# A change to a kernel

A Trainium2 kernel in raw Bass. Each change is traced through the code before it is run; then its result is given, and at the end why.

## The inputs

From the reference program:

~~~python
kernel_name = 'mk_gnn_preln_d1_gnn_r8_6d8190'
_drawn_inputs = setup_inputs
def setup_inputs(seed: int=0):
    np.random.seed(seed)
    _w = jnp.asarray
    def _rec_inputs():
        import jax
        import jax.numpy as jnp
        _gk = jax.random.key(seed)
        x = -0.0006008 + 1.001 * jax.random.normal(jax.random.fold_in(_gk, 1), (6250, 256), jnp.float32)
        _s = jax.random.randint(jax.random.fold_in(_gk, 2), (50000,), 0, 6250, jnp.int32)
        _d = jax.random.randint(jax.random.fold_in(_gk, 3), (50000,), 0, 6250, jnp.int32)
        _loop = jnp.arange(6250, dtype=jnp.int32)
        src = jnp.concatenate([_s, _d, _loop])
        dst = jnp.concatenate([_d, _s, _loop])
        _o = jnp.argsort(dst, stable=True)
        src = src[_o]
        dst = dst[_o]
        edge_attr_256 = -0.000128692 + 0.999872 * jax.random.normal(jax.random.fold_in(_gk, 12), (106250, 256), jnp.float32)
        return (x, src, dst, edge_attr_256)
    x, src, dst, edge_attr_256 = _rec_inputs()
    def _L0_gnn_setup():
        import jax, jax.numpy as jnp
        import numpy as np
        N_NODES = 1250
        N_EDGES = 20000
        D_IN = 256
        D_EDGE = 256
        D_HID = 256
        D_OUT = 256
        key = jax.random.key(seed)
        ks = jax.random.split(key, 12)
        s = 1.0 / np.sqrt(D_IN)
        se = 1.0 / np.sqrt(D_EDGE)
        sh = 1.0 / np.sqrt(D_HID)
        return {'nfeat': jax.random.normal(ks[0], (N_NODES, D_IN), dtype=jnp.float32), 'efeat': jax.random.normal(ks[1], (N_EDGES, D_EDGE), dtype=jnp.float32), 'src': jax.random.randint(ks[2], (N_EDGES,), 0, N_NODES, dtype=jnp.int32), 'dst': jax.random.randint(ks[3], (N_EDGES,), 0, N_NODES, dtype=jnp.int32), 'Wq': jax.random.uniform(ks[4], (D_IN, D_HID), jnp.float32, -s, s), 'bq': jax.random.uniform(ks[5], (D_HID,), jnp.float32, -s, s), 'Wk': jax.random.uniform(ks[6], (D_IN, D_HID), jnp.float32, -s, s), 'bk': jax.random.uniform(ks[7], (D_HID,), jnp.float32, -s, s), 'We': jax.random.uniform(ks[8], (D_EDGE, D_HID), jnp.float32, -se, se), 'be': jax.random.uniform(ks[9], (D_HID,), jnp.float32, -se, se), 'Wr': jax.random.uniform(ks[10], (D_HID, D_OUT), jnp.float32, -sh, sh), 'br': jax.random.uniform(ks[11], (D_OUT,), jnp.float32, -sh, sh)}
    _L0_gnn_all = _L0_gnn_setup()
    _L0_gnn_in = {k: v for k, v in _L0_gnn_all.items() if k in ('Wq', 'bq', 'Wk', 'bk', 'We', 'be', 'Wr', 'br')}
    del _L0_gnn_all
    return {'x': x, 'src': src, 'dst': dst, 'edge_attr_256': edge_attr_256, 'L0_gnn_Wq': _L0_gnn_in['Wq'], 'L0_gnn_bq': _L0_gnn_in['bq'], 'L0_gnn_Wk': _L0_gnn_in['Wk'], 'L0_gnn_bk': _L0_gnn_in['bk'], 'L0_gnn_We': _L0_gnn_in['We'], 'L0_gnn_be': _L0_gnn_in['be'], 'L0_gnn_Wr': _L0_gnn_in['Wr'], 'L0_gnn_br': _L0_gnn_in['br']}
def setup_inputs(seed=0):
    import zlib
    import numpy as np
    out = dict(_drawn_inputs(seed))
    spreads = {}
    factors = {'L0_gnn_br': 6.673}
    for name, (base, spread) in spreads.items():
        noise = np.random.default_rng([zlib.crc32(name.encode()), seed]).standard_normal(out[name].shape)
        drawn = base * np.exp(spread * noise) if base else spread * noise
        out[name] = jnp.asarray(drawn.astype(out[name].dtype))
    for name, factor in factors.items():
        out[name] = (out[name] * factor).astype(out[name].dtype)
    return out
~~~

## The kernel

This version passes the check below. Parts that the changes do not touch are left out, as marked.

~~~python
import numpy as np
import concourse.bass as bass
from concourse import mybir
from contextlib import ExitStack
LANES = 128
NODES = 6250
EDGES = 106250
D = 256
HALVES = D // LANES
BLOCKS = 52
ROWS = BLOCKS * LANES
TILES = 4
GROUP = TILES * LANES
GROUPS = -(-EDGES // GROUP)
UNROLL = 4
# ... lines 16 to 18 left out
WIN = 48
PASSES = -(-NODES // WIN)
NO_NODE = -1
FAR = 1 << 20
EPS = 1e-5
NODE_BLOCKS = 50
NODE_PAIRS = NODE_BLOCKS // 2
# ... lines 26 to 42 stand in the diff
TAIL = tuple(range(OUT_BODIES, -(-NODES // LANES)))
OUT_SPAN = (OUT_LAG - 2) * LANES
assert BODIES % 2 == 0 and Q_BODIES % 2 == 0 and BLOCKS == BODIES and (PASSES - 1) * WIN >= OUT_BODIES * LANES and len(TAIL) < NRING
assert NODE_BLOCKS * LANES >= PASSES * WIN and Q_BODIES + 2 < BODIES
assert GROUPS % UNROLL == 0 and GROUPS % CHUNKS == 0 and PASSES * WIN <= ROWS
def gnn_program(nc, x, dst_groups, dst_lanes, src_lanes, edges, Wq, bq, Wk, bk, We, be, Wr, br, out):
# ... lines 49 to 55 left out
    x_blocks = x.rearrange("(b p) d -> b p d", p=LANES)
# ... lines 57 to 60 left out
    with ctx:
# ... lines 62 to 65 left out
        def sem(name):
            return ctx.enter_context(nc.semaphore(name))
        ident = sb("ident", [LANES, LANES], F32)
        window_cols = sb("window_cols", [LANES, PASSES * WIN], I16)
# ... lines 70 to 73 left out
        src_idx = sb("src_idx", [LANES, GROUPS, TILES], I32)
        dst_idx = sb("dst_idx", [LANES, GROUPS, TILES], I32)
        rel_idx = sb("rel_idx", [LANES, GROUPS, TILES], F32)
# ... lines 77 to 84 left out
        before = sb("before", [LANES, 1], F32)
# ... lines 86 to 88 left out
        win_f = sb("win_f", [LANES, GROUPS], F32)
        win_tab = sb("win_tab", [LANES, GROUPS], I32)
        more_passes = sb("more_passes", [LANES, 1], I32)
        w_hi = sb("w_hi", [LANES, HALVES, 2 * D], F32R)
        w_lo = sb("w_lo", [LANES, HALVES, 2 * D], F32R)
        we_hi = sb("we_hi", [LANES, HALVES, D], F32R)
        we_lo = sb("we_lo", [LANES, HALVES, D], F32R)
        wr_hi = sb("wr_hi", [LANES, HALVES, D], F32R)
        wr_lo = sb("wr_lo", [LANES, HALVES, D], F32R)
        bq_hi = sb("bq_hi", [1, D], F32R)
        bq_lo = sb("bq_lo", [1, D], F32R)
        br_rows = sb("br_rows", [LANES, D], F32R)
        br_high = sb("br_high", [BR_LO + 1, D], F32R)
# ... lines 102 to 110 stand in the diff
        ft = sb("ft", [LANES, HALVES, ROWS], F32)
        edge = sb("edge", [LANES, 4, HALVES, GROUP], F32)
        edge_hi = sb("edge_hi", [LANES, 2, HALVES, GROUP], F32R)
# ... lines 114 to 116 left out
        q_win = sb("q_win", [2 * WIN + 2, 4, D], F32R)
# ... lines 118 to 122 left out
        m_lo = sb("m_lo", [LANES, 2, TILES * D], F32R)
        x_all = ft[:].rearrange("p h r -> p (h r)").rearrange("p (b d) -> p b d", d=D)
        out_x = pre[:, 0].rearrange("p (s d) -> p s d", d=D)
        result = pre[:, 1].rearrange("p (s d) -> p s d", d=D)
        k_out = k_rows[:, 0:2].rearrange("p s t d -> p (s t d)").rearrange("p (v n) -> p v n", n=2 * D)
        q_parts = m_hi[:].rearrange("p s (b d) -> p b s d", d=D)
        dst_g = pre[0:GPART, 0, :].bitcast(I32).rearrange("p (c e) -> p c e", c=CHUNKS)
        dst_f = pre[0:GPART, 1, :].rearrange("p (c e) -> p c e", c=CHUNKS)
        w_raw = k_rows[:, 2].rearrange("p t d -> p (t d)").rearrange("p (h n) -> p h n", h=HALVES)
        we_raw = k_rows[:, 3, 0:HALVES]
        wr_raw = k_rows[:, 3, HALVES:2 * HALVES]
        sum_rows = sb("sum_rows", [LANES, 2, D], F32)
        bias_raw = sb("bias_raw", [1, 3, D], F32)
# ... lines 136 to 143 stand in the diff
        p_tail = p_edge[:].rearrange("p s (v n) -> p (s v) n", v=2)
        p_sum = pb("p_sum", [LANES, 2, 512])
        p_turn = pb("p_turn", [LANES, 2, 512])
        p_res = p_turn[:, 1, 0:D]
        p_next = p_sum[:, 1, 0:D]
        p_first = p_edge[:].rearrange("p s (v n) -> p s v n", v=2)[:, :, :, 0:D]
        s_dst = sem("dst_loaded")
        s_lanes = sem("lanes_loaded")
        s_wk = sem("k_weights_loaded")
        s_wload = sem("q_weights_and_biases_loaded")
        s_brload = sem("output_bias_loaded")
        s_eload = sem("edge_weights_loaded")
# ... lines 156 to 158 left out
        s_prep = sem("prep_step")
# ... lines 160 to 162 left out
        s_wsplit = sem("node_weights_split")
        s_esplit = sem("edge_weights_split")
        s_zero = sem("zeroed")
        s_const = sem("constants_ready")
        s_later = sem("later_constants_ready")
        s_rsplit = sem("output_weights_split")
        s_blank = sem("bias_operands_blank")
        s_x = [sem(f"x_loaded_{c}") for c in range(len(NORM_PARTS))]
        s_bias = sem("bias_rows_added")
        s_bhi = sem("bias_hi_ready")
        s_blo = sem("bias_lo_ready")
        s_bqrow = sem("bias_rows_in_q_windows")
        s_norm = sem("layernorm_step")
# ... lines 176 to 185 stand in the diff
        s_kp = sem("k_product_done")
        s_qp = sem("q_product_done")
        s_kcopy = sem("k_copied")
        s_qhi = sem("q_hi_ready")
        s_qlo = sem("q_lo_ready")
        s_kstore = [sem(f"k_table_stored_{v}") for v in range(NRING)]
        s_qfirst = sem("first_q_stored")
        s_xq = sem("q_x_loaded")
        s_hq = sem("q_h_ready")
# ... lines 195 to 233 left out
        def after(eng, semaphore, n):
            if isinstance(n, int) and n < 0:
                return
            eng.wait_ge(semaphore, n + 1)
        def k_stored(eng, i):
            if i < 0:
                return
            eng.wait_ge(s_kstore[i % NRING], 16 * (i // NRING + 1))
# ... lines 242 to 261 left out
        def out_block(it):
            return (it + OUT_BODIES) % BODIES
        block = ctx.enter_context(nc.Block())
# ... lines 265 to 272 stand in the diff
            load_x(1)
            sp.dma_start(dst_g[:], dst_groups.rearrange("(p c) e -> p c e", c=CHUNKS)).then_inc(s_dst, 16)
            for c in range(2, len(NORM_PARTS)):
                load_x(c)
            load_weight(Wq, w_raw[:, :, D:2 * D], s_wload)
            for n, b_ap in enumerate((bq, bk, be)):
                sp.dma_start(bias_raw[:, n, :], b_ap.rearrange("(a n) -> a n", a=1)).then_inc(s_wload, 16)
            sp.wait_ge(s_blank_sums, 1)
            for row in (0, BR_LO):
                sp.dma_start(br_raw[row:row + 1, :], br.rearrange("(a n) -> a n", a=1)).then_inc(s_brload, 16)
            load_weight(We, we_raw[:], s_eload)
# ... lines 284 to 295 stand in the diff
            def load_edge(it, u):
                body, slot, n, _, gb = visit(it, u)
                after(sp, s_ehi, n - 4)
                after(sp, s_elo, n - 4)
                g = gb * UNROLL + slot
                src = edges[g] if isinstance(g, int) else edges[bass.ds(g, 1)].rearrange("a p h e -> (a p) h e")
# ... lines 302 to 322 stand in the diff
                body, slot, n, _, gb = visit(it, u)
                after(sp, s_pick, n - 4)
                g = gb * UNROLL + slot
                sp.dma_start(rel_row[:, slot, :], rel_table[bass.ds(g, 1), :].to_broadcast([2 * WIN, GROUP]))\
# ... lines 327 to 336 left out
            def load_next_x(it):
                source = one_block(x_blocks, it + FIRST_Q)
                after(sp, s_hq, it - 1)
                sp.dma_start(xq, source).then_inc(s_xq, 16)
            def store_next_q(it):
                if isinstance(it, int):
                    target = q_blocks[:, it + FIRST_Q].rearrange("s p d -> p s d")
                else:
                    target = q_blocks[:, bass.ds(it + FIRST_Q, 1)].rearrange("s a p d -> (a p) s d")
                after(sp, s_qnhi, it)
                after(sp, s_qnlo, it)
                sp.dma_start(target.bitcast(F32), q_next.bitcast(F32)).then_inc(s_qnext, 16)
# ... lines 349 to 365 stand in the diff
                sp.dma_start(out_x[:, 1 + t, :], x_blocks[b]).then_inc(s_xtail, 16)
            def load_out_x(it):
                source = one_block(x_blocks, out_block(it))
# ... lines 369 to 418 left out
        def _(pool):
            linked = [0]
            def link(ins):
                linked[0] += 1
                ins.then_inc(s_norm, 1)
                pool.wait_ge(s_norm, linked[0])
            nc.gpsimd.memset(ident[:], 0.0).then_inc(s_zero, 1)
            nc.gpsimd.iota(lane_raw[:], pattern=[[WIN, PASSES]], base=0, channel_multiplier=1,
                           allow_small_or_imprecise_dtypes=True).then_inc(s_const, 1)
            nc.gpsimd.iota(lane_id[:], pattern=[[0, 1]], base=0, channel_multiplier=1,
                           allow_small_or_imprecise_dtypes=True).then_inc(s_const, 1)
# ... lines 430 to 455 stand in the diff
                pool.wait_ge(s_blank, 2)
                for row in (0, BR_LO):
                    nc.gpsimd.memset(bias_lanes[row:row + 1, :].bitcast(F32), 1.0).then_inc(s_blank, 1)
# ... lines 459 to 477 stand in the diff
                _, slot, n, _, _ = visit(it, u)
                after(pool, s_idx, n)
# ... lines 480 to 499 left out
        def _(act):
            def deviation(part):
                act.wait_ge(s_var, part + 1)
                nc.scalar.activation(norm_of(root, part), norm_of(var, part), ACT.Sqrt).then_inc(s_root, 1)
            act.dma_start(w_raw[:, :, 0:D], Wk.rearrange("(h p) n -> p h n", p=LANES)).then_inc(s_wk, 16)
            act.wait_ge(s_const, 3)
# ... lines 506 to 547 stand in the diff
                nc.scalar.copy(idx[:, slot, :], src_idx[:, bass.ds(gb * UNROLL + slot, 1), :]
                               .rearrange("p a t -> p (a t)")).then_inc(s_idx, 1)
            def edge_high(it, u):
                body, slot, n, _, _ = visit(it, u)
# ... lines 552 to 557 stand in the diff
                after(act, s_prod, n - 2)
                after(act, s_pick, n - 1)
                act.sem_inc(s_go_act, 1)
                nc.scalar.activation(gap[:], rel_row[:, slot, :], ACT.Abs, scale=-1.0,
                                     bias=lane_node[:, bass.ds(ps, 1)]).then_inc(s_gap, 1)
# ... lines 563 to 576 left out
            def ft_high(it):
# ... lines 578 to 581 left out
                nc.scalar.activation(hT_hi[:, 0, :].rearrange("p (h n) -> p h n", h=HALVES),
                                     ft[:, :, block_cols], ACT.Copy).then_inc(s_fhi, 1)
            def next_h(it):
# ... lines 585 to 592 stand in the diff
                nc.scalar.activation(hT_hi[:, 1, :], p_next, ACT.Copy).then_inc(s_hqhi, 1)
            def next_q_high(it):
# ... lines 595 to 597 left out
                nc.scalar.activation(q_next[:, 0, :], p_next, ACT.Copy).then_inc(s_qnhi, 1)
            def steps(it, first=False, last=False, q=False):
                for u in range(UNROLL):
# ... lines 601 to 611 left out
                    if not (last and u + 2 >= UNROLL):
                        make_pick(it, u + 2)
                    if not (first and u < 1):
# ... lines 615 to 637 stand in the diff
            steps(0, first=True, q=True)
            with act.Fori(1, Q_BODIES) as it:
                steps(it, q=True)
            with act.Fori(Q_BODIES, bodies - 1) as it:
# ... lines 642 to 644 left out
            act.wait_ge(s_ft, bodies * UNROLL)
            for t, b in enumerate(TAIL):
                nc.scalar.activation(hT_hi[:, 1 + t, :].rearrange("p (h n) -> p h n", h=HALVES),
                                     ft[:, :, b * LANES:(b + 1) * LANES], ACT.Copy).then_inc(s_fhi, 1)
        @block.vector
        def _(dve):
            linked = [0]
            def link(ins):
                linked[0] += 1
# ... lines 654 to 675 stand in the diff
                link(nc.vector.tensor_tensor(spans[:], ranges[:, 1, :], ranges[:, 0, :], ALU.subtract))
# ... lines 677 to 682 stand in the diff
                link(nc.vector.tensor_scalar(before[:], before[:], float(Q_SPAN), None, ALU.is_le))
                link(nc.vector.tensor_tensor(in_order[:], in_order[:], before[:], ALU.mult))
                link(nc.vector.tensor_scalar(narrow[:], span[:], float(WIN - 1), None, ALU.is_le))
                link(nc.vector.tensor_tensor(narrow[:], narrow[:], in_order[:], ALU.mult))
            def window_starts():
                nc.vector.tensor_scalar(win_f[:], ranges[:, 0, :], float(NODES - WIN), narrow[:],
                                        ALU.min, ALU.mult).then_inc(s_prep, 1)
                nc.vector.tensor_scalar(win_g[:], low_g[:], float(NODES - WIN), narrow[0:GPART, :],
                                        ALU.min, ALU.mult).then_inc(s_prep, 1)
                nc.vector.tensor_scalar(more_passes[:], narrow[:], float(1 - PASSES), float(PASSES - 1),
                                        ALU.mult, ALU.add).then_inc(s_prep, 1)
                nc.vector.tensor_scalar(lane_wrap[:], lane_id[:], float(WIN), float(WIN), ALU.is_ge, ALU.mult)\
                    .then_inc(s_prep, 1)
            def group_nodes(c):
                dve.wait_ge(s_prep, SPAN_STEPS + 4)
                nc.vector.tensor_scalar(rel_g[:, c, :], dst_g[:, c, :], win_g[:, c:c + 1], None,
                                        ALU.subtract).then_inc(s_prep, 1)
            def window_table():
                nc.vector.tensor_copy(win_tab[:], win_f[:]).then_inc(s_prep, 1)
                nc.vector.tensor_scalar(lane_node[:], lane_raw[:], lane_wrap[:], None, ALU.subtract)\
                    .then_inc(s_prep, 1)
                dve.wait_ge(s_prep, PREP_STEPS)
# ... lines 705 to 762 stand in the diff
                nc.vector.tensor_tensor(edge_lo[:, slot % 2], edge[:, slot], edge_hi[:, slot % 2].bitcast(F32),
                                        ALU.subtract).then_inc(s_elo, 1)
# ... lines 765 to 820 left out
            def steps(it, first=False, last=False, q=False):
                for u in range(UNROLL):
# ... lines 823 to 838 left out
                        next_q_low(it)
                    if u == 2:
# ... lines 841 to 859 stand in the diff
            bodies = passes_of(dve)
            steps(0, first=True, q=True)
            with dve.Fori(1, Q_BODIES) as it:
# ... lines 863 to 881 left out
        def _(pe):
            def split_product(target, a_hi, a_lo, b_hi, b_lo, start=True, stop=True):
                for h in range(HALVES):
                    for n, (a, b) in enumerate(((a_hi, b_hi), (a_hi, b_lo), (a_lo, b_hi))):
                        ins = nc.tensor.matmul(target, a(h), b[:, h, :], start=(start and h == 0 and n == 0),
                                               stop=(stop and h == HALVES - 1 and n == 2))
                return ins
            wk_hi, wk_lo = w_hi[:, :, 0:D], w_lo[:, :, 0:D]
# ... lines 890 to 897 stand in the diff
                        ins = nc.tensor.transpose(p_turn[:, i % 2, j * D + h * LANES:j * D + (h + 1) * LANES],
                                                  hn[:, (2 * i + j) % NRING, h * LANES:(h + 1) * LANES], ident[:])
                ins.then_inc(s_hT, 1)
# ... lines 901 to 925 stand in the diff
            def edge_product(it, u):
                body, slot, n, _, _ = visit(it, u)
# ... lines 928 to 1049 left out
~~~

## The check

Each version is built for the chip and then run in the instruction-level simulator with its race detector on. The run must end, and the outputs must be finite and agree with the reference within bounds. A version can fail by a data race, a semaphore race, a deadlock, NaN or inf, wrong values, a read of memory that it has not written, or a refusal by the build. The simulator fills memory that was never written with NaN and refuses most reads of bytes that still belong to an earlier tile.

## Change 1, to the kernel above

~~~diff
--- before.py
+++ after.py
@@ -26,17 +26,19 @@
 FIRST_PAIRS = 2
 PAIR_ORDER = tuple(range(FIRST_PAIRS, NODE_PAIRS)) + tuple(range(FIRST_PAIRS))
 BLOCK_ORDER = tuple(2 * v + i for v in PAIR_ORDER for i in range(2))
-NORM_PARTS = ((4, 8), (8, 16), (16, 28), (28, 40), (40, NODE_BLOCKS), (0, 4))
-NORM_ENDS = tuple(sum(e - s for s, e in NORM_PARTS[:c + 1]) for c in range(len(NORM_PARTS)))
+NORM_PARTS = ((0, 4), (4, 8), (8, 16), (16, 28), (28, 40), (40, NODE_BLOCKS))
+FIRST_PAIR = tuple(a // 2 for a, _ in NORM_PARTS)
 NRING = 4
 FIRST_Q = NRING
 Q_BODIES = NODE_BLOCKS - FIRST_Q
 Q_SPAN = 2 * LANES - WIN
 CLEARS = 10
 BR_LO = 32
-NORM_STEPS = (None, 0, 3, 8, 12, 13)
-STATS_AHEAD = 12
-STATS_PER_PAIR = (4, 4, 4) + (3,) * 22
+STATS_AHEAD = 8
+STATS_PER_PAIR = 4
+LANE_COPIES = 22
+POOL_TAKES_BOTH = (8, 10, 12, 14, 16, 18, 20)
+CLEAR_FROM = 6
 LEAD = 2
 OUT_LAG = 6
 OUT_BODIES = BODIES - OUT_LAG
@@ -102,9 +104,11 @@
         bias_lanes = sb("bias_lanes", [LANES, LANES], F32R)
         stats = sb("stats", [LANES, BLOCKS, 6], F32)
         norm = sb("norm", [LANES, 6, BLOCKS], F32)
-        mean2, diff, var, root, rstd, shift = (norm[:, i, :] for i in range(6))
+        minus_mean, diff, var, root, rstd, shift = (norm[:, i, :] for i in range(6))
         def norm_of(a, part):
             return a[:, NORM_PARTS[part][0]:NORM_PARTS[part][1]]
+        def at(a, k):
+            return a[:, k:k + 1]
         hn = sb("hn", [LANES, NRING, D], F32)
         hT_hi = sb("hT_hi", [LANES, NRING, D], F32R)
         hT_lo = sb("hT_lo", [LANES, NRING, D], F32R)
@@ -136,8 +140,11 @@
         br_raw = sum_rows[:, 0, :]
         xq, hq = hn[:, 0, :], hn[:, 1, :]
         q_next = hn[:, 2:4, :].bitcast(F32R)
-        hT2_hi = hT_hi[:].rearrange("p (a b) d -> p a (b d)", a=2)
-        hT2_lo = hT_lo[:].rearrange("p (a b) d -> p a (b d)", a=2)
+        def pair_ring(own, more):
+            own = own[:].rearrange("p (a b) d -> p a (b d)", a=2)
+            more = more.rearrange("p (a n) -> p a n", a=2)
+            return (own[:, 0], own[:, 1], more[:, 0], more[:, 1])
+        pair_hi, pair_lo = pair_ring(hT_hi, m_lo[:, 0]), pair_ring(hT_lo, m_lo[:, 1])
         body_base, ahead = win_f, spans
         gap = rel_g[0:2 * WIN, 0, :]
         p_edge = pb("p_edge", [LANES, 2, TILES * D])
@@ -176,10 +183,13 @@
         s_var = sem("variance_ready")
         s_root = sem("deviation_ready")
         s_inv = sem("reciprocal_ready")
-        s_shift = sem("scale_and_shift_ready")
+        s_mean = sem("means_ready")
+        s_rstd = sem("rstd_ready")
+        s_shift = sem("shift_ready")
         s_stats = sem("row_statistics_ready")
         s_cleared = sem("ft_cleared")
-        s_hn = sem("hn_ready")
+        s_hn0 = sem("hn_of_first_blocks_ready")
+        s_hn1 = sem("hn_of_second_blocks_ready")
         s_hT = sem("h_transposed")
         s_hhi = sem("hT_hi_ready")
         s_hlo = sem("hT_lo_ready")
@@ -265,8 +275,11 @@
         @block.sync
         def _(sp):
             def load_x(c):
-                blocks = slice(*NORM_PARTS[c])
-                sp.dma_start(x_all[:, blocks, :], x_blocks[blocks].rearrange("b p d -> p b d")).then_inc(s_x[c], 16)
+                first, end = NORM_PARTS[c]
+                for b0, b1 in ((first + FIRST_Q, min(end + FIRST_Q, NODE_BLOCKS)), (0, end - Q_BODIES)):
+                    if b0 < b1:
+                        sp.dma_start(x_all[:, b0:b1, :], x_blocks[b0:b1].rearrange("b p d -> p b d"))\
+                            .then_inc(s_x[c], 16)
             def load_weight(w_ap, dst, loaded):
                 sp.dma_start(dst, w_ap.rearrange("(h p) n -> p h n", p=LANES)).then_inc(loaded, 16)
             load_x(0)
@@ -284,12 +297,12 @@
             load_weight(Wr, wr_raw[:], s_eload)
             def store_k(i):
                 v = PAIR_ORDER[i]
-                after(sp, s_kcopy, i)
+                after(sp, s_kcopy, 2 * i + 1)
                 sp.dma_start(k_blocks[2 * v:2 * v + 2].rearrange("b p d -> p b d"),
                              k_out[:, i % NRING, :].rearrange("p (b d) -> p b d", d=D)).then_inc(s_kstore[i % NRING], 16)
             def store_first_q(v):
-                after(sp, s_qhi, v)
-                after(sp, s_qlo, v)
+                after(sp, s_qhi, 2 * v + 1)
+                after(sp, s_qlo, 2 * v + 1)
                 for b in (2 * v, 2 * v + 1):
                     sp.dma_start(q_blocks[:, b].rearrange("s p d -> p s d").bitcast(F32),
                                  q_parts[:, b].bitcast(F32)).then_inc(s_qfirst, 16)
@@ -302,21 +315,27 @@
                 sp.dma_start(edge[:, slot], src).then_inc(s_edge[slot], 16)
             for i in range(NODE_PAIRS):
                 store_k(i)
-                if i == 13:
+                if i == 14:
                     sp.wait_ge(s_prep, 4)
                     sp.dma_start(range_table[0].rearrange("(p c) -> p c", c=CHUNKS), low_g[:]).then_inc(s_range, 16)
                     sp.dma_start(range_table[1].rearrange("(p c) -> p c", c=CHUNKS), top_g[:]).then_inc(s_range, 16)
-                if i == 9:
+                if i == 8:
                     sp.dma_start(dst_idx[:], dst_lanes).then_inc(s_lanes, 16)
-                if i == 15:
+                if i == 10:
+                    sp.dma_start(src_idx[:], src_lanes).then_inc(s_lanes, 16)
+                if i == 16:
                     sp.wait_ge(s_range, 32)
                     sp.dma_start(ranges[:], range_table.unsqueeze(0).to_broadcast([LANES, 2, GROUPS]))\
                         .then_inc(s_ranges, 16)
-                if i == 11:
-                    sp.dma_start(src_idx[:], src_lanes).then_inc(s_lanes, 16)
-                if i in (12, 14, 16, 18):
-                    load_edge(0, (12, 14, 16, 18).index(i))
+                if i in (11, 13, 15, 17):
+                    load_edge(0, (11, 13, 15, 17).index(i))
                 if i == 21:
+                    sp.wait_ge(s_blo, 2)
+                    for n, part in enumerate((bq_hi, bq_lo)):
+                        sp.dma_start(q_win[2 * WIN + n:2 * WIN + n + 1, :, :].bitcast(F32),
+                                     part[:].bitcast(F32).unsqueeze(1).to_broadcast([1, UNROLL, D]))\
+                            .then_inc(s_bqrow, 16)
+                if i == 23:
                     sp.wait_ge(s_prep, PREP_STEPS - 2)
                     sp.dma_start(rel_table.rearrange("(p c) e -> p c e", c=CHUNKS), rel_g[:]).then_inc(s_rel, 16)
             def load_row(it, u):
@@ -349,17 +368,13 @@
             sp.wait_ge(s_rel, 16)
             for u in range(UNROLL):
                 load_row(0, u)
-            sp.wait_ge(s_blo, 2)
-            for n, part in enumerate((bq_hi, bq_lo)):
-                sp.dma_start(q_win[2 * WIN + n:2 * WIN + n + 1, :, :].bitcast(F32),
-                             part[:].bitcast(F32).unsqueeze(1).to_broadcast([1, UNROLL, D])).then_inc(s_bqrow, 16)
             for v in range(FIRST_PAIRS):
                 store_first_q(v)
             bodies = passes_of(sp)
             sp.wait_ge(s_qfirst, 16 * FIRST_Q)
             for u in range(UNROLL):
                 load_window(0, u)
-            sp.wait_ge(s_hn, NODE_BLOCKS)
+            sp.wait_ge(s_hT, NODE_PAIRS)
             load_next_x(0)
             sp.wait_ge(s_prep, PREP_STEPS)
             for t, b in enumerate(TAIL):
@@ -430,26 +445,37 @@
             pool.wait_ge(s_zero, 1)
             nc.gpsimd.affine_select(out=ident[:], in_=ident[:], compare_op=ALU.not_equal, fill=1.0, base=0,
                                     pattern=[[-1, LANES]], channel_multiplier=1).then_inc(s_const, 1)
+            nc.gpsimd.iota(window_cols[:], pattern=[[1, PASSES * WIN]], base=0, channel_multiplier=0,
+                           allow_small_or_imprecise_dtypes=True).then_inc(s_later, 1)
+            def mean(part):
+                blocks = slice(*NORM_PARTS[part])
+                m = norm_of(minus_mean, part)
+                pool.wait_ge(s_stats, NORM_PARTS[part][1])
+                link(nc.gpsimd.tensor_tensor(m, stats[:, blocks, 1], stats[:, blocks, 4], ALU.add))
+                nc.gpsimd.tensor_scalar(m, m, -0.5, None, ALU.mult).then_inc(s_mean, 1)
             def variance(part):
                 blocks = slice(*NORM_PARTS[part])
-                m, d, v = (norm_of(a, part) for a in (mean2, diff, var))
-                pool.wait_ge(s_stats, NORM_ENDS[part])
-                link(nc.gpsimd.tensor_tensor(m, stats[:, blocks, 1], stats[:, blocks, 4], ALU.add))
+                d, v = (norm_of(a, part) for a in (diff, var))
                 link(nc.gpsimd.tensor_tensor(d, stats[:, blocks, 1], stats[:, blocks, 4], ALU.subtract))
                 link(nc.gpsimd.tensor_tensor(d, d, d, ALU.mult))
                 link(nc.gpsimd.tensor_scalar(d, d, D / 4.0, None, ALU.mult))
                 link(nc.gpsimd.tensor_tensor(v, stats[:, blocks, 2], stats[:, blocks, 5], ALU.add))
                 link(nc.gpsimd.tensor_tensor(v, d, v, ALU.add))
                 nc.gpsimd.tensor_scalar(v, v, 1.0 / D, EPS, ALU.mult, ALU.add).then_inc(s_var, 1)
-            def scale_and_shift(part):
-                m, d, v, r, t = (norm_of(a, part) for a in (mean2, diff, var, rstd, shift))
+            def refine(part):
+                d, v, r = (norm_of(a, part) for a in (diff, var, rstd))
+                pool.wait_ge(s_var, part + 1)
                 pool.wait_ge(s_inv, part + 1)
                 link(nc.gpsimd.tensor_tensor(d, r, r, ALU.mult))
                 link(nc.gpsimd.tensor_tensor(d, d, v, ALU.mult))
                 link(nc.gpsimd.tensor_scalar(d, d, -0.5, 1.5, ALU.mult, ALU.add))
-                link(nc.gpsimd.tensor_tensor(r, r, d, ALU.mult))
-                link(nc.gpsimd.tensor_tensor(t, m, r, ALU.mult))
-                nc.gpsimd.tensor_scalar(t, t, -0.5, None, ALU.mult).then_inc(s_shift, 1)
+                nc.gpsimd.tensor_tensor(r, r, d, ALU.mult).then_inc(s_rstd, 1)
+            def centre(i, j):
+                k = 2 * i + j
+                pool.wait_ge(s_mean, max(p for p, f in enumerate(FIRST_PAIR) if f <= i) + 1)
+                after(pool, s_hT, i - 2)
+                nc.gpsimd.tensor_scalar(hn[:, k % NRING, :], x_all[:, BLOCK_ORDER[k], :], at(minus_mean, k), 0.0,
+                                        ALU.add, ALU.max).then_inc((s_hn0, s_hn1)[j], 1)
             def later_constants():
                 nc.gpsimd.memset(bias_lanes[:].bitcast(F32), 0.0).then_inc(s_blank, 1)
                 nc.gpsimd.memset(br_rows[:].bitcast(F32), 0.0).then_inc(s_blank, 1)
@@ -459,19 +485,40 @@
                     pool.wait_ge(s_blank, 3 if row == 0 else 4)
                 nc.gpsimd.iota(body_base[:], pattern=[[LANES, BODIES], [0, UNROLL]], base=0, channel_multiplier=0,
                                allow_small_or_imprecise_dtypes=True).then_inc(s_later, 1)
-                nc.gpsimd.iota(window_cols[:], pattern=[[1, PASSES * WIN]], base=0, channel_multiplier=0,
-                               allow_small_or_imprecise_dtypes=True).then_inc(s_later, 1)
-            for part in range(len(NORM_PARTS)):
-                variance(part)
-                scale_and_shift(part)
-                if part == 2:
-                    later_constants()
             clear_blocks = [slice(c * BLOCKS // CLEARS, (c + 1) * BLOCKS // CLEARS) for c in range(CLEARS)]
             ready_at = [max([BLOCK_ORDER.index(b) + 1 for b in range(c.start, min(c.stop, NODE_BLOCKS))], default=0)
                         for c in clear_blocks]
-            for c in sorted(range(CLEARS), key=lambda c: ready_at[c]):
-                pool.wait_ge(s_hn, ready_at[c])
+            clears = sorted(range(CLEARS), key=lambda c: ready_at[c])
+            def clear(c):
+                pool.wait_ge(s_hn0, (ready_at[c] + 1) // 2)
+                pool.wait_ge(s_hn1, ready_at[c] // 2)
                 nc.gpsimd.memset(x_all[:, clear_blocks[c], :], 0.0).then_inc(s_cleared, 1)
+            for i in range(NODE_PAIRS):
+                if i in FIRST_PAIR:
+                    mean(FIRST_PAIR.index(i))
+                centre(i, 0)
+                if i in POOL_TAKES_BOTH:
+                    pool.wait_ge(s_hn1, i)
+                    centre(i, 1)
+                if i - 2 in FIRST_PAIR:
+                    refine(FIRST_PAIR.index(i - 2))
+                if i == 1:
+                    variance(0)
+                elif i > 0 and i in FIRST_PAIR:
+                    variance(FIRST_PAIR.index(i))
+                if i == 7:
+                    later_constants()
+                if i >= CLEAR_FROM:
+                    while clears and ready_at[clears[0]] <= 2 * i - 2:
+                        clear(clears.pop(0))
+            pool.wait_ge(s_mean, len(NORM_PARTS))
+            pool.wait_ge(s_rstd, len(NORM_PARTS))
+            nc.gpsimd.tensor_tensor(shift[:, 0:NODE_BLOCKS], minus_mean[:, 0:NODE_BLOCKS], rstd[:, 0:NODE_BLOCKS],
+                                    ALU.mult).then_inc(s_shift, 1)
+            for c in clears:
+                clear(c)
+            for v in range(NODE_PAIRS - NRING, NODE_PAIRS):
+                k_stored(pool, v)
             for v in range(NODE_PAIRS - NRING, NODE_PAIRS):
                 k_stored(pool, v)
             def gather(it, u):
@@ -506,42 +553,30 @@
             nc.scalar.activation(table_of[:], ident[:, 0:1], ACT.Sqrt).then_inc(s_table, 1)
             act.wait_ge(s_wk, 16)
             nc.scalar.activation(w_hi[:, :, 0:D], w_raw[:, :, 0:D], ACT.Copy).then_inc(s_wsplit, 1)
-            deviation(0)
-            def make_h(i):
-                b = 2 * PAIR_ORDER[i]
-                starts = [s for s, _ in NORM_PARTS]
-                if b in starts:
-                    act.wait_ge(s_shift, starts.index(b) + 1)
+            def centre(i):
+                k = 2 * i + 1
+                act.wait_ge(s_mean, max(p for p, f in enumerate(FIRST_PAIR) if f <= i) + 1)
                 after(act, s_hT, i - 2)
-                for j in range(2):
-                    nc.scalar.activation(hn[:, (2 * i + j) % NRING, :], x_all[:, b + j, :], ACT.Relu,
-                                         bias=shift[:, b + j:b + j + 1], scale=rstd[:, b + j:b + j + 1])\
-                        .then_inc(s_hn, 1)
+                if i - 1 in POOL_TAKES_BOTH:
+                    act.wait_ge(s_hn1, i)
+                nc.scalar.activation(hn[:, k % NRING, :], x_all[:, BLOCK_ORDER[k], :], ACT.Relu,
+                                     bias=at(minus_mean, k)).then_inc(s_hn1, 1)
             def h_hi(i):
                 after(act, s_hT, i)
-                after(act, s_kp, i - 2)
-                nc.scalar.activation(hT2_hi[:, i % 2, :], p_turn[:, i % 2, :], ACT.Copy).then_inc(s_hhi, 1)
+                after(act, s_kp, i - NRING)
+                nc.scalar.activation(pair_hi[i % NRING], p_turn[:, i % 2, :], ACT.Copy).then_inc(s_hhi, 1)
             def copy_k(i):
+                act.wait_ge(s_rstd, max(p for p, f in enumerate(FIRST_PAIR) if f <= i) + 1)
                 after(act, s_kp, i)
                 k_stored(act, i - NRING)
-                nc.scalar.activation(k_out[:, i % NRING, :], p_sum[:, i % 2, :], ACT.Copy).then_inc(s_kcopy, 1)
+                for j in range(2):
+                    nc.scalar.activation(k_out[:, i % NRING, j * D:(j + 1) * D], p_sum[:, i % 2, j * D:(j + 1) * D],
+                                         ACT.Copy, scale=at(rstd, 2 * i + j)).then_inc(s_kcopy, 1)
             def first_q_high(v):
                 after(act, s_qp, v)
-                nc.scalar.activation(q_parts[:, 2 * v:2 * v + 2, 0], p_first[:, v], ACT.Copy).then_inc(s_qhi, 1)
-            make_h(0)
-            for i in range(NODE_PAIRS):
-                if i + 1 < NODE_PAIRS:
-                    make_h(i + 1)
-                h_hi(i)
-                if i > 0:
-                    copy_k(i - 1)
-                for part in range(1, len(NORM_PARTS)):
-                    if i == NORM_STEPS[part]:
-                        deviation(part)
-                if i == 8:
-                    act.wait_ge(s_wload, 16 * 4)
-                    nc.scalar.activation(w_hi[:, :, D:2 * D], w_raw[:, :, D:2 * D], ACT.Copy).then_inc(s_wsplit, 1)
-            copy_k(NODE_PAIRS - 1)
+                for j in range(2):
+                    nc.scalar.activation(q_parts[:, 2 * v + j, 0], p_first[:, v, j], ACT.Copy,
+                                         scale=at(rstd, BLOCK_ORDER.index(2 * v + j))).then_inc(s_qhi, 1)
             def copy_idx(it, u):
                 _, slot, n, _, gb = visit(it, u)
                 after(act, s_pre, n - 4)
@@ -552,6 +587,47 @@
                 act.wait_ge(s_edge[slot], 16 * (body + 1))
                 after(act, s_prod, n - 2)
                 nc.scalar.activation(edge_hi[:, slot % 2], edge[:, slot], ACT.Copy).then_inc(s_ehi, 1)
+            centre(0)
+            centre(1)
+            for i in range(NODE_PAIRS):
+                h_hi(i)
+                if i > 1:
+                    copy_k(i - 2)
+                if i + 2 < NODE_PAIRS and i + 2 not in POOL_TAKES_BOTH:
+                    centre(i + 2)
+                if i == 1:
+                    deviation(0)
+                elif i > 0 and i in FIRST_PAIR:
+                    deviation(FIRST_PAIR.index(i))
+                if i == 6:
+                    act.wait_ge(s_wload, 16 * 4)
+                    nc.scalar.activation(w_hi[:, :, D:2 * D], w_raw[:, :, D:2 * D], ACT.Copy).then_inc(s_wsplit, 1)
+                if i == 10:
+                    act.wait_ge(s_eload, 16 * 2)
+                    nc.scalar.activation(we_hi[:], we_raw[:], ACT.Copy).then_inc(s_esplit, 1)
+                if i == 12:
+                    nc.scalar.activation(wr_hi[:], wr_raw[:], ACT.Copy).then_inc(s_rsplit, 1)
+                if i == 14:
+                    act.wait_ge(s_brload, 16 * 2)
+                    act.wait_ge(s_blank, 4)
+                    nc.scalar.activation(br_rows[0:1, :], br_raw[0:1, :], ACT.Copy).then_inc(s_bhi, 1)
+                    nc.scalar.activation(br_high[BR_LO:BR_LO + 1, :], br_raw[BR_LO:BR_LO + 1, :], ACT.Copy)\
+                        .then_inc(s_bhi, 1)
+                if i == 16:
+                    edge_high(0, 0)
+                if i == 18:
+                    act.wait_ge(s_bias, 2)
+                    nc.scalar.activation(bq_hi[:], bias_raw[:, 0, :], ACT.Copy).then_inc(s_bhi, 1)
+                if i == 20:
+                    edge_high(0, 1)
+                if i == LANE_COPIES:
+                    act.wait_ge(s_lanes, 32)
+                    for u in range(3):
+                        copy_idx(0, u)
+            copy_k(NODE_PAIRS - 2)
+            copy_k(NODE_PAIRS - 1)
+            for v in range(FIRST_PAIRS):
+                first_q_high(v)
             def make_pick(it, u):
                 body, slot, n, ps, _ = visit(it, u)
                 act.wait_ge(s_row[slot], 16 * (body + 1))
@@ -585,8 +661,8 @@
                 after(act, s_hqT, it - 1)
                 act.wait_ge(s_xq, (it + 1) * 16)
                 act.sem_inc(s_go_act, 1)
-                nc.scalar.activation(hq, xq, ACT.Relu, bias=shift[:, bass.ds(it + FIRST_Q, 1)],
-                                     scale=rstd[:, bass.ds(it + FIRST_Q, 1)]).then_inc(s_hq, 1)
+                nc.scalar.activation(hq, xq, ACT.Relu, bias=shift[:, bass.ds(it, 1)],
+                                     scale=rstd[:, bass.ds(it, 1)]).then_inc(s_hq, 1)
             def next_h_high(it):
                 after(act, s_hqT, it)
                 after(act, s_qnp, it - 1)
@@ -615,23 +691,7 @@
                         take_sum(it, u - 1)
                     if u == 1:
                         ft_high(it)
-            act.wait_ge(s_lanes, 32)
-            for u in range(3):
-                copy_idx(0, u)
-            act.wait_ge(s_eload, 16 * 2)
-            nc.scalar.activation(we_hi[:], we_raw[:], ACT.Copy).then_inc(s_esplit, 1)
-            act.wait_ge(s_bias, 2)
-            nc.scalar.activation(bq_hi[:], bias_raw[:, 0, :], ACT.Copy).then_inc(s_bhi, 1)
-            edge_high(0, 0)
-            for v in range(FIRST_PAIRS):
-                first_q_high(v)
-            nc.scalar.activation(wr_hi[:], wr_raw[:], ACT.Copy).then_inc(s_rsplit, 1)
-            act.wait_ge(s_brload, 16 * 2)
-            act.wait_ge(s_blank, 4)
-            nc.scalar.activation(br_rows[0:1, :], br_raw[0:1, :], ACT.Copy).then_inc(s_bhi, 1)
-            nc.scalar.activation(br_high[BR_LO:BR_LO + 1, :], br_raw[BR_LO:BR_LO + 1, :], ACT.Copy)\
-                .then_inc(s_bhi, 1)
-            edge_high(0, 1)
+            act.wait_ge(s_shift, 1)
             bodies = passes_of(act)
             for u in range(2):
                 make_pick(0, u)
@@ -654,22 +714,25 @@
                 ins.then_inc(s_prep, 1)
                 dve.wait_ge(s_prep, linked[0])
             def row_statistics(k):
-                if k == 0 or k in NORM_ENDS:
-                    dve.wait_ge(s_x[((0,) + NORM_ENDS).index(k)], 16)
-                b = BLOCK_ORDER[k]
-                nc.vector.bn_stats(stats[:, b, :], x_all[:, b, :]).then_inc(s_stats, 1)
+                for c, (first, end) in enumerate(NORM_PARTS):
+                    if k == first:
+                        dve.wait_ge(s_x[c], 16 if end <= Q_BODIES else 32)
+                nc.vector.bn_stats(stats[:, k, :], x_all[:, BLOCK_ORDER[k], :]).then_inc(s_stats, 1)
             def inverse(part):
                 dve.wait_ge(s_root, part + 1)
                 nc.vector.reciprocal(norm_of(rstd, part), norm_of(root, part)).then_inc(s_inv, 1)
             def h_lo(i):
                 after(dve, s_hhi, i)
-                after(dve, s_kp, i - 2)
-                nc.vector.tensor_tensor(hT2_lo[:, i % 2, :], p_turn[:, i % 2, :], hT2_hi[:, i % 2, :].bitcast(F32),
+                after(dve, s_kp, i - NRING)
+                nc.vector.tensor_tensor(pair_lo[i % NRING], p_turn[:, i % 2, :], pair_hi[i % NRING].bitcast(F32),
                                         ALU.subtract).then_inc(s_hlo, 1)
             def first_q_low(v):
-                after(dve, s_qhi, v)
-                nc.vector.tensor_tensor(q_parts[:, 2 * v:2 * v + 2, 1], p_first[:, v],
-                                        q_parts[:, 2 * v:2 * v + 2, 0].bitcast(F32), ALU.subtract).then_inc(s_qlo, 1)
+                for j in range(2):
+                    after(dve, s_qhi, 2 * v + j)
+                    nc.vector.scalar_tensor_tensor(q_parts[:, 2 * v + j, 1], p_first[:, v, j],
+                                                   at(rstd, BLOCK_ORDER.index(2 * v + j)),
+                                                   q_parts[:, 2 * v + j, 0].bitcast(F32), ALU.mult, ALU.subtract)\
+                        .then_inc(s_qlo, 1)
             def widest_span():
                 dve.wait_ge(s_later, 2)
                 dve.wait_ge(s_ranges, 16)
@@ -677,6 +740,7 @@
                 link(nc.vector.tensor_reduce(span[:], spans[:], axis=AX.X, op=ALU.max))
                 link(nc.vector.scalar_tensor_tensor(ahead[:], ranges[:, 0, :], float(NODES - WIN), body_base[:],
                                                     ALU.min, ALU.subtract))
+            def order_of_windows():
                 link(nc.vector.tensor_reduce(behind[:], ahead[:], axis=AX.X, op=ALU.min))
                 link(nc.vector.tensor_reduce(before[:], ahead[:], axis=AX.X, op=ALU.max))
                 link(nc.vector.tensor_scalar(in_order[:], behind[:], float(-OUT_SPAN), None, ALU.is_ge))
@@ -705,58 +769,67 @@
                 dve.sem_inc(s_tab, 1)
             nc.vector.memset(sum_rows[:], 0.0).then_inc(s_blank_sums, 1)
             nc.vector.memset(pick[2 * WIN:2 * WIN + 2, :, :].bitcast(F32), 1.0).then_inc(s_pick1, 1)
-            for k in range(NORM_ENDS[0]):
+            for k in range(NORM_PARTS[0][1]):
                 row_statistics(k)
             dve.wait_ge(s_wsplit, 1)
             nc.vector.tensor_tensor(w_lo[:, :, 0:D], w_raw[:, :, 0:D], w_hi[:, :, 0:D].bitcast(F32),
                                     ALU.subtract).then_inc(s_klow, 1)
-            for k in range(NORM_ENDS[0], NORM_ENDS[0] + 5):
+            for k in range(NORM_PARTS[0][1], STATS_AHEAD):
                 row_statistics(k)
-            inverse(0)
-            for k in range(NORM_ENDS[0] + 5, STATS_AHEAD):
-                row_statistics(k)
-            ready = STATS_AHEAD
             dve.wait_ge(s_const, 3)
             for i in range(NODE_PAIRS):
                 h_lo(i)
-                for part in range(1, len(NORM_PARTS)):
-                    if i == NORM_STEPS[part]:
-                        inverse(part)
-                for k in range(ready, min(ready + STATS_PER_PAIR[i], NODE_BLOCKS)):
+                if i == 1:
+                    inverse(0)
+                for k in range(STATS_AHEAD + STATS_PER_PAIR * i,
+                               min(STATS_AHEAD + STATS_PER_PAIR * (i + 1), NODE_BLOCKS)):
                     row_statistics(k)
-                ready += STATS_PER_PAIR[i]
-                if i == 9:
+                if i > 0 and i in FIRST_PAIR:
+                    inverse(FIRST_PAIR.index(i))
+                if i == 11:
                     dve.wait_ge(s_dst, 16)
                     link(nc.vector.tensor_reduce(top_g[:], dst_g[:], axis=AX.X, op=ALU.max))
-                if i == 10:
+                if i == 12:
                     link(nc.vector.tensor_scalar(dst_f[:], dst_g[:], 0.0, float(FAR), ALU.is_lt, ALU.mult))
-                if i == 11:
+                if i == 13:
                     link(nc.vector.tensor_tensor(dst_f[:], dst_f[:], dst_g[:], ALU.add))
-                if i == 12:
+                if i == 14:
                     link(nc.vector.tensor_reduce(low_g[:], dst_f[:], axis=AX.X, op=ALU.min))
-                if i == 13:
+                if i == 15:
                     dve.wait_ge(s_wsplit, 2)
                     nc.vector.tensor_tensor(w_lo[:, :, D:2 * D], w_raw[:, :, D:2 * D],
                                             w_hi[:, :, D:2 * D].bitcast(F32), ALU.subtract).then_inc(s_blo, 1)
-                if i == 14:
+                if i == 16:
                     dve.wait_ge(s_wload, 16 * 4)
                     nc.vector.tensor_tensor(bias_raw[:, 0, :], bias_raw[:, 0, :], bias_raw[:, 1, :], ALU.add)\
                         .then_inc(s_bias, 1)
                     dve.wait_ge(s_bias, 1)
                     nc.vector.tensor_tensor(bias_raw[:, 0, :], bias_raw[:, 0, :], bias_raw[:, 2, :], ALU.add)\
                         .then_inc(s_bias, 1)
-                if i == 16:
+                if i == 17:
+                    dve.wait_ge(s_esplit, 1)
+                    nc.vector.tensor_tensor(we_lo[:], we_raw[:], we_hi[:].bitcast(F32), ALU.subtract)\
+                        .then_inc(s_esplit, 1)
+                if i == 18:
+                    dve.wait_ge(s_rsplit, 1)
+                    nc.vector.tensor_tensor(wr_lo[:], wr_raw[:], wr_hi[:].bitcast(F32), ALU.subtract)\
+                        .then_inc(s_rsplit, 1)
+                if i == 19:
+                    dve.wait_ge(s_bhi, 3)
+                    nc.vector.tensor_tensor(bq_lo[:], bias_raw[:, 0, :], bq_hi[:].bitcast(F32), ALU.subtract)\
+                        .then_inc(s_blo, 1)
+                    nc.vector.tensor_tensor(br_rows[BR_LO:BR_LO + 1, :], br_raw[BR_LO:BR_LO + 1, :],
+                                            br_high[BR_LO:BR_LO + 1, :].bitcast(F32), ALU.subtract).then_inc(s_blo, 1)
+                if i == 20:
                     widest_span()
-                if i == 17:
+                if i == 21:
+                    order_of_windows()
+                if i == 22:
                     window_starts()
-                if i in (18, 19):
-                    group_nodes(i - 18)
-                if i == 20:
+                    group_nodes(0)
+                    group_nodes(1)
+                if i == 23:
                     window_table()
-                if i == 22:
-                    dve.wait_ge(s_lanes, 32)
-                    nc.vector.tensor_tensor(rel_idx[:], dst_idx[:], win_f[:].unsqueeze(2).to_broadcast(
-                        [LANES, GROUPS, TILES]), ALU.subtract).then_inc(s_prep, 1)
             def edge_low(it, u):
                 body, slot, n, _, _ = visit(it, u)
                 after(dve, s_ehi, n)
@@ -841,19 +914,12 @@
                         if not first:
                             finish(it - 1)
                         ft_low(it)
-            dve.wait_ge(s_esplit, 1)
-            nc.vector.tensor_tensor(we_lo[:], we_raw[:], we_hi[:].bitcast(F32), ALU.subtract).then_inc(s_esplit, 1)
-            dve.wait_ge(s_bhi, 1)
-            nc.vector.tensor_tensor(bq_lo[:], bias_raw[:, 0, :], bq_hi[:].bitcast(F32), ALU.subtract)\
-                .then_inc(s_blo, 1)
-            edge_low(0, 0)
             for v in range(FIRST_PAIRS):
                 first_q_low(v)
-            dve.wait_ge(s_bhi, 3)
-            dve.wait_ge(s_rsplit, 1)
-            nc.vector.tensor_tensor(wr_lo[:], wr_raw[:], wr_hi[:].bitcast(F32), ALU.subtract).then_inc(s_rsplit, 1)
-            nc.vector.tensor_tensor(br_rows[BR_LO:BR_LO + 1, :], br_raw[BR_LO:BR_LO + 1, :],
-                                    br_high[BR_LO:BR_LO + 1, :].bitcast(F32), ALU.subtract).then_inc(s_blo, 1)
+            edge_low(0, 0)
+            dve.wait_ge(s_lanes, 32)
+            nc.vector.tensor_tensor(rel_idx[:], dst_idx[:], win_f[:].unsqueeze(2).to_broadcast(
+                [LANES, GROUPS, TILES]), ALU.subtract).then_inc(s_prep, 1)
             edge_low(0, 1)
             dve.wait_ge(s_prep, PREP_STEPS + 1)
             dve.wait_ge(s_cleared, CLEARS)
@@ -890,8 +956,11 @@
             wq_hi, wq_lo = w_hi[:, :, D:2 * D], w_lo[:, :, D:2 * D]
             def turned(t, u):
                 return lambda h: t[:, u, h * LANES:(h + 1) * LANES]
+            def turned_pair(ring, i, j):
+                return lambda h: ring[i % NRING][:, j * D + h * LANES:j * D + (h + 1) * LANES]
             def turn_h(i):
-                after(pe, s_hn, 2 * i + 1)
+                after(pe, s_hn0, i)
+                after(pe, s_hn1, i)
                 after(pe, s_hlo, i - 2)
                 for j in range(2):
                     for h in range(HALVES):
@@ -901,25 +970,25 @@
             def k_product(i):
                 after(pe, s_hhi, i)
                 after(pe, s_hlo, i)
-                after(pe, s_kcopy, i - 2)
+                after(pe, s_kcopy, 2 * (i - 2) + 1)
                 for j in range(2):
-                    u = (2 * i + j) % NRING
-                    ins = split_product(p_sum[:, i % 2, j * D:(j + 1) * D], turned(hT_hi, u), turned(hT_lo, u),
-                                        wk_hi, wk_lo)
+                    ins = split_product(p_sum[:, i % 2, j * D:(j + 1) * D], turned_pair(pair_hi, i, j),
+                                        turned_pair(pair_lo, i, j), wk_hi, wk_lo)
                 ins.then_inc(s_kp, 1)
             def first_q_product(v):
                 i = PAIR_ORDER.index(v)
                 for j in range(2):
-                    u = (2 * i + j) % NRING
-                    ins = split_product(p_first[:, v, j], turned(hT_hi, u), turned(hT_lo, u), wq_hi, wq_lo)
+                    ins = split_product(p_first[:, v, j], turned_pair(pair_hi, i, j), turned_pair(pair_lo, i, j),
+                                        wq_hi, wq_lo)
                 ins.then_inc(s_qp, 1)
             pe.wait_ge(s_const, 3)
             turn_h(0)
+            turn_h(1)
             pe.wait_ge(s_klow, 1)
             for i in range(NODE_PAIRS):
-                if i + 1 < NODE_PAIRS:
-                    turn_h(i + 1)
                 k_product(i)
+                if i + 2 < NODE_PAIRS:
+                    turn_h(i + 2)
             pe.wait_ge(s_blo, 1)
             for v in range(FIRST_PAIRS):
                 first_q_product(v)
~~~

### Trace

1. Hunks in diff order.
 - Constants: `NORM_PARTS` becomes ranges of positions; `FIRST_PAIR`, `POOL_TAKES_BOTH` and `CLEAR_FROM` are new; 4 statistics per pair.
 - Buffers: `mean2` becomes `minus_mean`; a four-slot pair ring takes `hT_hi`/`hT_lo` plus halves of `m_lo`.
 - Semaphores: `s_mean`, `s_rstd`, `s_hn0`, `s_hn1` are new; `s_hn` is gone.
 - SP: split x load, doubled `s_kcopy`/`s_qhi`/`s_qlo` counts, moved DMAs, bias rows at i=21.
 - Pool: mean, variance, refine and centre interleaved with clears; one `shift` product; `k_stored` loop twice.
 - ACT: centre, scaled `copy_k` and `first_q_high`; weight, bias, edge and index copies move into the loop.
 - DVE: statistics by position, moved preparation, `scalar_tensor_tensor` in `first_q_low`.
 - PE: two turns ahead, pair-ring operands.

2. Positions. `BLOCK_ORDER[k]` is k+4 for k<46, then 0..3. `load_x(0)` gives `(4,8)` and an empty `(0,-42)`. Part 5 gives `(44,50)` and `(0,4)`, two DMAs on `s_x[5]`; `16 if end <= Q_BODIES else 32` picks 32, as 50>46. A partial count therefore releases nothing. `next_h` reads column `it` for block `it + FIRST_Q`, again position = block - 4, up to 45.

3. Algebra. `hn` is now max(x - mean, 0), and rstd is positive, so it factors out of the product. The stationary operand is [d, node], so nodes are output partitions and `scale=at(rstd, 2 * i + j)` is the right [P,1]. `bk` is folded into the q bias, so scaling K loses none.

4. Statistics and means. Before the loop 8 rows are counted; after DVE trip i, 8+4(i+1). Pool means at i=0,2,4,8,14,20 need 4,8,16,28,40,50, met before the loop twice and then after DVE trips 1,4,7,10. No mean waits for a trip that needs it.

5. Does the start deadlock? Pool centres pairs 0 and 1 and runs `variance(0)`; ACT centres the odd positions. PE turns 0 and 1. ACT trip 0: `h_hi(0)`, `centre(2)` needs `s_mean`>=2, from pool i=2 before its refine. ACT trip 1: `h_hi(1)`, `centre(3)` needs `s_hT`>=2, then `deviation(0)`. DVE trip 1 inverts; pool `refine(0)` at i=2 proceeds. ACT trip 2: `copy_k(0)` needs `s_rstd`>=1, then `centre(4)` needs `mean(2)` at pool i=4, whose 16 rows came in DVE trip 1. `deviation(1)` follows, DVE trip 2 inverts, pool `refine(1)` at i=4 goes on. No cycle.

6. Middle and end. Part 3: pool i=8 does `mean(3)`, `centre(8,0)`, waits `s_hn1`>=8 (ACT `centre(7)`, trip 5), `centre(8,1)`, `variance(3)`. ACT trip 7's `centre(9)` waits `s_hn1`>=9, just that increment. Part 5: ACT trip 20 does `centre(22)`, then deviation; DVE trip 20 inverts before `widest_span`; pool refines at 22, and `copy_k(20)` at ACT trip 22 gets its count.

7. Can `s_hn1` be met by the wrong increments? Both engines raise it. Pool waits `s_hn1`>=i before index i; ACT, when `i - 1 in POOL_TAKES_BOTH`, waits >=i. For 8..21 every handover is chained, so no count is ambiguous.

8. Ring reuse. `hn` slots repeat every two pairs; both centres wait `s_hT`>=i-1. `h_hi(i)` and `h_lo(i)` wait `s_kp`>=i-3, so `k_product(i-4)` is done with slot i%4. `p_turn` bank i%2: `turn_h(i)` waits `s_hlo`>=i-1, and `h_lo` itself follows `h_hi`, so two engines never share that bank. `p_sum` bank i%2: `2 * (i - 2) + 1` gives >=2(i-1), both copies of i-2; i=0,1 give negatives and skip.

9. `m_lo` as a ring: the first Q products read pairs 23 and 24, slots 3 and 0. ACT passes both `s_qp` waits in `first_q_high` and DVE passes `s_qhi` four times before any main-loop work, so the later writes to `hT_*` and `m_lo` on these engines come after. `first_q_low` has one PSUM input, a pointer scalar and an SBUF input, which is legal. ACT may read `p_first[:, v, 1]` while DVE reads `[:, v, 0]`: each is its own 2 KiB bank. Refined rstd reaches DVE through ACT's `s_rstd` wait and `s_qhi`.

10. Could an unseen wait on `s_qlo` now pass early before p_edge is reused? `edge_low(0,0)` and `(0,1)` now follow all of `first_q_low`; the Trainium skill says VectorE's queue is strict FIFO. Edge products depend on `s_elo` by their operands, although their wait lines are left out. Even a bare count of 2 means v=0, the slot of the first product. The suspicion fades, not fully visible.

11. Clears. `x_all` is `ft`. `clear` waits `s_hn0`>=ceil(ready/2) and `s_hn1`>=floor(ready/2), covering all centre reads; statistics precede these through `s_mean`. Clear 9 (blocks 46..51) has ready 46 and runs at i=24; clear 0 needs 50 and is left for the final loop. Ten increments result.

12. Moved preparation. SP i=14 waits `s_prep` 4 from DVE trip 14, already past as `copy_k(14)` needs `h_lo(14)` and DVE needs no SP work there. Ranges go out at SP 16, before DVE 20. `s_bhi` order changes to br, br, bq, but DVE waits 3 at trip 19, supplied by ACT 14 and 18; ACT 18 needs `s_bias` 2 from DVE 16. SP 21 waits `s_blo` 2, which is still `bq_lo`. `edge_high(0,0)` at ACT 16 has its load issued at SP 11. `s_lanes` 32 comes from SP 8 and 10. SP 23 waits for the group steps of DVE 22.

13. Index copies at ACT 22 could release gathers into `k_rows` while `k_out` and `w_raw` are live, but pool passes `k_stored` for pairs 21..24 first; the second loop repeats waits already true. `load_next_x` waits `s_hT`>=25, the last reads of `hn`. ACT's `s_shift` wait precedes the first `next_h`, and pool produces shift after all six `s_rstd`.

14. The riskiest new access is the shared `hn`/`s_hn1` handover, closed by `pool.wait_ge(s_hn1, i)` and `act.wait_ge(s_hn1, i)`. What remains is whether left-out lines count `s_kcopy` or `s_qlo`. The forecast is a pass.

Verdict before the run: it passes the check (chance of passing: 84 in 100).

### Result

The version passed the check. It also gave the right result on a Trainium2 chip.

## Why change 1 passed

A near version failed with a data race:

~~~text
RaceCondition: Single-core race (core 0)
READ(norm) without proper synchronization with prior op WRITE(norm) which is Pool instruction #12, but this READ is only synchronized with Pool instructions through #11.
Prior Instruction I-1136 :  PL TensorScalarPtr wait:S[layernorm_step]>=1 out=[dt.float32@norm_set:[[312, 128], [1, 4]]] in=[dt.float32@norm_set:[[312, 128], [1, 4]], -0.5] op0=AluOpType.mult reverse0=False op1=AluOpType.bypass reverse1=False apply_transpose=False is_tensor_scalar_addr=False is_scalar_tensor_tensor=False is_tensor_tensor_scan=False negate_second_output=False  update:S[means_ready]++1
[cut]
~~~

From that version to this one:

~~~diff
--- before.py
+++ after.py
@@ -465,4 +465,5 @@
             def refine(part):
                 d, v, r = (norm_of(a, part) for a in (diff, var, rstd))
+                pool.wait_ge(s_var, part + 1)
                 pool.wait_ge(s_inv, part + 1)
                 link(nc.gpsimd.tensor_tensor(d, r, r, ALU.mult))
@@ -472,4 +473,5 @@
             def centre(i, j):
                 k = 2 * i + j
+                pool.wait_ge(s_mean, max(p for p, f in enumerate(FIRST_PAIR) if f <= i) + 1)
                 after(pool, s_hT, i - 2)
                 nc.gpsimd.tensor_scalar(hn[:, k % NRING, :], x_all[:, BLOCK_ORDER[k], :], at(minus_mean, k), 0.0,
@@ -500,5 +502,4 @@
                     centre(i, 1)
                 if i - 2 in FIRST_PAIR:
-                    pool.wait_ge(s_mean, FIRST_PAIR.index(i - 2) + 1)
                     refine(FIRST_PAIR.index(i - 2))
                 if i == 1:
@@ -511,4 +512,5 @@
                     while clears and ready_at[clears[0]] <= 2 * i - 2:
                         clear(clears.pop(0))
+            pool.wait_ge(s_mean, len(NORM_PARTS))
             pool.wait_ge(s_rstd, len(NORM_PARTS))
             nc.gpsimd.tensor_tensor(shift[:, 0:NODE_BLOCKS], minus_mean[:, 0:NODE_BLOCKS], rstd[:, 0:NODE_BLOCKS],
~~~

Likely place: Pool's `mean(part)` ends with `nc.gpsimd.tensor_scalar(m, m, -0.5, None, ALU.mult).then_inc(s_mean, 1)`. For part 0, `centre(0, 0)` on Pool then reads `at(minus_mean, 0)` as its scalar. Of the instructions between, `after(pool, s_hT, i - 2)` returns at once for i=0, so only `pool.wait_ge(s_mean, max(p for p, f in enumerate(FIRST_PAIR) if f <= i) + 1)` orders the read after the write. It asks for 1 at i=0, exactly that increment.

The near version had no such wait in `centre`; its `pool.wait_ge(s_mean, FIRST_PAIR.index(i - 2) + 1)` stood before `refine`, first reached at i=2. The message names the write: mult by -0.5, four columns of `norm`, `update:S[means_ready]++1`, which is the end of `mean(0)`. It says a READ of `norm` was synchronized only through Pool #11, while the write is #12. The reader is cut; `centre(0, 0)` is likely, since ACT's `centre` waits on `s_mean`.

The rule comes from the message: program order on Pool does not cover a read of what the previous Pool instruction wrote; a completion wait or an explicit drain must. The earlier kernel computed `m` under `link` before its later Pool readers. The near version on a chip: not run.

The trace in hindsight. No step examined Pool's own read of `minus_mean` after `mean`; step 11 used `s_mean` only for statistics, and step 14 ranked the `hn` handover as riskiest. So the deciding wait was passed over, though steps 4 to 8 close real risks of order and reuse. Step 12 is false in "already past as `copy_k(14)` needs `h_lo(14)`": `h_lo(14)` comes before the fourth `s_prep` step in DVE trip 14, so the count may still be 3; `sp.wait_ge(s_prep, 4)` itself supplies the order. Steps 10 and 14 left open whether left-out lines count `s_qlo` or `s_kcopy`; the passing run settles those doubts for the simulator and shows a right result on the chip.

To carry over. When per-engine work is regrouped so that one Pool instruction produces a value and a following Pool instruction takes it as an operand, check that a wait that proves the producer complete, or an explicit drain, stands between them.
